# A change to a kernel

A Trainium2 kernel in raw Bass. Each change is traced through the code before it is run; then its result is given, and at the end why.

## The inputs

From the reference program:

~~~python
kernel_name = 'mk_early_fusion_d2_tok_img768_r4_d95af8'
~~~

The reference program's inputs, by name, type and shape:

~~~text
x: float32 [8, 3, 96, 96]
txt: float32 [8, 128, 192]
L0_tok_ln_w: float32 [3, 96, 96]
L0_tok_ln_b: float32 [3, 96, 96]
L0_tok_conv_w: float32 [3, 3, 1, 1]
L0_tok_conv_b: float32 [3]
L0_tok_proj_w: float32 [192, 768]
L0_tok_proj_b: float32 [192]
L0_tok_pos_emb: float32 [1, 36, 192]
L0_attn_qkv_w: float32 [576, 192]
L0_attn_qkv_b: float32 [576]
L0_attn_proj_w: float32 [192, 192]
L0_attn_proj_b: float32 [192]
L0_ffn_gate_w: float32 [16, 192]
L0_ffn_w1: float32 [16, 512, 192]
L0_ffn_w2: float32 [16, 192, 512]
L0_ffn_w3: float32 [16, 512, 192]
L0_ffn_sw1: float32 [1024, 192]
L0_ffn_sw2: float32 [192, 1024]
L0_ffn_sw3: float32 [1024, 192]
L1_attn_W_Q: float32 [12, 192, 64]
L1_attn_W_K: float32 [12, 192, 64]
L1_attn_W_V: float32 [12, 192, 64]
L1_attn_W_O: float32 [12, 64, 192]
L1_attn_b_Q: float32 [12, 64]
L1_attn_b_K: float32 [12, 64]
L1_attn_b_V: float32 [12, 64]
L1_attn_b_O: float32 [192]
L1_ffn_router_w: float32 [192, 8]
L1_ffn_w_gate: float32 [8, 192, 192]
L1_ffn_w_up: float32 [8, 192, 192]
L1_ffn_w_down: float32 [8, 192, 192]
L1_ffn_ws_gate: float32 [192, 768]
L1_ffn_ws_up: float32 [192, 768]
L1_ffn_ws_down: float32 [768, 192]
L1_ffn_sg_w: float32 [192, 1]
L1_ffn_sg_b: float32 [1]
~~~

## The kernel

This version passes the check below. Parts that the changes do not touch are left out, as marked.

~~~python
from contextlib import ExitStack
import concourse.bass as bass
from concourse import mybir
ALU = mybir.AluOpType
ACT = mybir.ActivationFunctionType
AX = mybir.AxisListType
F32 = mybir.dt.float32
BF16 = mybir.dt.bfloat16
I32 = mybir.dt.int32
U32 = mybir.dt.uint32
ds = bass.ds
B = 8
D = 192
KC = 96
NP = 36
TXT = 128
N = NP + TXT
P = N // 2
T = 2 * B
HEADS = 12
EPS = 1e-5
G = 3
PAIRS = HEADS // G
SLOTS = 128
ACCROSS = 11
# ... lines 26 to 29 left out
def layer_shapes(layer):
# ... lines 31 to 37 left out
    s.hidden = (512, 192)[layer]
    s.mc = (128, 96)[layer]
    s.shared = (1024, 768)[layer]
# ... lines 41 to 55 left out
    s.nch = s.hidden // s.mc
    s.sch = s.shared // 128
    s.s_jobs = s.sch // 2
    s.nt = (2 * B * N + s.e * (SLOTS - 1)) // SLOTS
    assert s.jobs % 4 == 0 and s.nt % 2 == 0
    return s
C_ID = 0
C_TRI = C_ID + 128
C_M0 = C_TRI + P
C_M1 = C_M0 + P
C_STEP = C_M1 + N
C_TILE = C_STEP + ACCROSS
C_DESC = [C_TILE + 36, C_TILE + 36 + 16]
C_BEF = [C_DESC[1] + 8, C_DESC[1] + 8 + 256]
C_ALL = C_BEF[1] + 64
def build(nc, a, out):
    L = [layer_shapes(0), layer_shapes(1)]
    with ExitStack() as ctx:
        def sb(name, shape, dt=F32):
            return ctx.enter_context(nc.sbuf_tensor(name, shape, dt))
        def sem(name):
            return ctx.enter_context(nc.semaphore(name))
        ps = ctx.enter_context(nc.psum_tensor("ps", [128, 8, 512], F32))
        RING, PSE, PSO, PSA = 0, 4, 6, 7
        H = sb("H", [P, T, D])
        XN = sb("XN", [P, T, D])
        XT = sb("XT", [KC, 2, B * N])
        consts = sb("consts", [128, C_ALL])
# ... lines 84 to 86 left out
        ones = sb("ones", [128, 128])
        zeros = sb("zeros", [128, 6 * D])
        half = sb("half", [128, 16])
        eps2 = sb("eps2", [P, 2])
        carrier = sb("carrier", [P, 2])
        wqk = sb("wqk", [KC + 1, 2, 2 * 768])
        wv = sb("wv", [KC + 1, 2, 768])
        wo = sb("wo", [128, 6, D])
        bo = sb("bo", [1, D])
        wr = sb("wr", [KC + 1, 2, 16])
        stats = sb("stats", [P, 2, 6])
        mv = sb("mv", [P, 2, 2])
        ve = sb("ve", [P, 2])
# ... lines 100 to 110 left out
        V = [sb(f"V{u}", [P, 2, 768]) for u in range(2)]
# ... lines 112 to 116 left out
        ET = [sb(f"ET{i}", [P, 2, N]) for i in range(2)]
        OT = sb("OT", [128, 6, N])
        LG = sb("LG", [P, T, 17])
        wg = sb("wg", [KC, 2, 1024])
        wu = sb("wu", [KC, 2, 1024])
        wd = sb("wd", [128, 8, D])
        sg = [sb(f"sg{i}", [128, 512]) for i in range(2)]
        gT = [sb(f"gT{i}", [128, 8, N]) for i in range(2)]
        w13_whole = [sb(f"w13_{i}", [128, 2, 1024]) for i in range(2)]
        w13 = [x[0:KC, :, :] for x in w13_whole]
        w2 = [sb(f"w2_{i}", [128, 4, D]) for i in range(2)]
        xs = [sb(f"xs{i}", [SLOTS, D]) for i in range(2)]
        xsT = [sb(f"xsT{i}", [KC, 2, SLOTS]) for i in range(2)]
        hg = [sb(f"hg{i}", [128, 4, SLOTS]) for i in range(2)]
# ... lines 131 to 141 left out
        chosen = sb("chosen", [P, T, E16])
# ... lines 143 to 149 left out
        last = sb("last", [P, E16])
        r_id = sb("r_id", [1, 36, E16])
        idf = sb("idf", [1, 36])
        expert = [sb(f"expert{i}", [1, 36], I32) for i in range(2)]
        pos = sb("pos", [P, T, E16])
        slotf = sb("slotf", [P, T])
        slot = [sb(f"slot{i}", [P, T], U32) for i in range(2)]
        alpha = sb("alpha", [P, T])
        first, second = (x[:, :, :].rearrange("p k n -> p (k n)") for x in w13_whole)
        xp = first[:, 0:B * 6 * NP].rearrange("p (b n) -> p b n", b=B)
        pf = second[:, 0:6 * D].rearrange("p (j d) -> p j d", j=6)
        at = 6 * D
# ... lines 162 to 175 left out
        Xs = [nc.dram_tensor(f"sorted_rows{i}", (L[i].nt * SLOTS, D), F32, kind="Internal").ap() for i in range(2)]
        Ys = [nc.dram_tensor(f"expert_out{i}", (L[i].nt * SLOTS, D), F32, kind="Internal").ap() for i in range(2)]
# ... lines 178 to 181 left out
        zero_fill = sem("zero_fill")
        stored = sem("stored")
        def layer_signals(i):
# ... lines 185 to 230 left out
            m.d_used = sem(f"d_used_L{i}")
            m.xs0 = sem(f"xs0_L{i}")
            m.xs1 = sem(f"xs1_L{i}")
            m.w13_0 = sem(f"w13_0_L{i}")
            m.w13_1 = sem(f"w13_1_L{i}")
            m.w2_0 = sem(f"w2_0_L{i}")
            m.w2_1 = sem(f"w2_1_L{i}")
            m.xs_T = sem(f"xs_T_L{i}")
            m.xsT_made = sem(f"xsT_made_L{i}")
            m.h_full = sem(f"h_full_L{i}")
            m.silu2 = sem(f"silu2_L{i}")
            m.hg_made = sem(f"hg_made_L{i}")
            m.y_full = sem(f"y_full_L{i}")
# ... lines 244 to 252 left out
        S = [layer_signals(0), layer_signals(1)]
        block = ctx.enter_context(nc.Block())
        def klen(c, s):
            return P if c.causal and s == 0 else N
        @block.sync
        def _(sp):
# ... lines 259 to 271 left out
            def load_shared(i):
                c, m = L[i], S[i]
                for dst, name in ((wg[:, :, 0:c.shared], "wg"), (wu[:, :, 0:c.shared], "wu"), (wd[:, 0:c.sch, :], "wd")):
                    sp.dma_start(dst, a[f"{name}{i}"]).then_inc(m.ld_shared, 16)
            def load_experts(i):
                c, m = L[i], S[i]
                sp.wait_ge(m.tile_ids, 1)
                def weights(j, u, first):
                    if not first:
                        sp.wait_ge(m.h_full, j - 1)
                    e = sp.value_load(expert[i][0:1, ds(j, 1)], min_val=0, max_val=c.e - 1)
                    sp.dma_start(w13[u][:, :, 0:2 * c.hidden], a[f"w13_{i}"][ds(e, 1)].rearrange("e p k n -> p (e k) n")).then_inc((m.w13_0, m.w13_1)[u], 16)
                    if not first:
                        sp.wait_ge(m.y_full, j - 1)
                    sp.dma_start(w2[u][0:c.mc, 0:c.nch, :], a[f"w2_{i}"][ds(e, 1)].rearrange("e p k n -> p (e k) n")).then_inc((m.w2_0, m.w2_1)[u], 16)
                def rows(j, u, first):
                    if not first:
                        sp.wait_ge(m.xs_T, j - 1)
                    sp.dma_start(xs[u][:], Xs[i][ds(j * SLOTS, SLOTS), :]).then_inc((m.xs0, m.xs1)[u], 16)
                for u in range(2):
                    weights(u, u, True)
                sp.wait_ge(m.scat, 16 * 2 * T)
                for u in range(2):
                    rows(u, u, True)
                with sp.Fori(1, c.nt // 2) as k:
                    for u in range(2):
                        rows(2 * k + u, u, False)
                        weights(2 * k + u, u, False)
            load_attention(0)
            sp.wait_ge(tk_mm, 1)
            sp.wait_ge(tk, 1 + B + 9)
            load_shared(0)
            sp.wait_ge(const_made, 3)
            for i in range(2):
                flat = Xs[i].rearrange("(p n) d -> p (n d)", p=128)
                w = flat.shape[1]
                step = 6 * D
                for o in range(0, w, step):
                    n = min(step, w - o)
                    sp.dma_start(flat[:, o:o + n], zeros[:, 0:n]).then_inc(zero_fill, 16)
            sp.wait_ge(S[0].router, B)
            load_attention(1)
# ... lines 314 to 323 left out
        def _(pe):
            def mm(o, l, r, start=True, stop=True):
                return nc.tensor.matmul(o, l, r, start=start, stop=stop, skip_group_check=True)
# ... lines 327 to 442 left out
                def route(b):
                    pe.wait_ge(m.xT2, b + 1)
                    for s in range(2):
                        o_ = ps[0:P, PSA, s * c.ew:(s + 1) * c.ew]
                        mm(o_, xT2[0:KC, 0, s * P:(s + 1) * P], wr[0:KC, 0, 0:c.ew], True, False)
                        x_ = mm(o_, xT2[:, 1, s * P:(s + 1) * P], wr[:, 1, 0:c.ew], False, True)
                    x_.then_inc(m.router, 1)
                def body(b, u, first, is_last):
                    if first:
                        for g in range(2):
                            for s in range(2):
                                scores(b, g, s, True)
                        turn_x(b + 1)
                    else:
                        pair(b - 1, 2, False, 1 - u, b, 0, False)
                        if not is_last:
                            turn_x(b + 1)
                        pair(b - 1, 3, False, 1 - u, b, 1, False)
                        out_project(b - 1)
                    pair(b, 0, first, u, b, 2, first)
                    pair(b, 1, first, u, b, 3, first)
                    if not first:
                        turn_x2(b - 1)
                    if not is_last:
                        project(b + 1, False)
                    if not first:
                        route(b - 1)
# ... lines 470 to 479 left out
                out_project(B - 1)
                turn_x2(B - 1)
                route(B - 1)
            def shared(i):
                c, m = L[i], S[i]
                def up(b, u, first):
                    for j in range(c.s_jobs):
                        if not (first and j < 2):
                            pe.wait_ge(m.gu_used, c.s_jobs * b + j - 1)
                        p = (u * c.s_jobs + j) % 2
                        for w, bank in ((wg, p), (wu, 2 + p)):
                            for n in range(2):
                                col = (2 * j + n) * 128
                                for k in range(2):
                                    x_ = mm(ps[:, bank, n * N:(n + 1) * N], w[:, k, col:col + 128],
                                            XT[:, k, ds(b * N, N)], k == 0, k == 1)
                        x_.then_inc(m.gu_full, 1)
                def down(b, u, first):
                    pe.wait_ge(m.gu_used, c.s_jobs * (b + 1))
                    for s in range(2):
                        if not first:
                            pe.wait_ge(m.d_used, 2 * b + s - 1)
                        for q in range(c.sch):
                            x_ = mm(ps[0:P, 4 + s, 0:D], gT[u][:, q, s * P:(s + 1) * P], wd[:, q, :], q == 0, q == c.sch - 1)
                        x_.then_inc(m.d_full, 1)
                pe.wait_ge(m.ld_shared, 16 * 3)
                pe.wait_ge(m.xT_saved, B)
                pe.wait_ge(m.logits, B)
                up(0, 0, True)
                pe.wait_ge(m.oh_made, 1)
                mm(ps[0:P, 6, 0:T * c.e], consts[0:P, C_TRI:C_TRI + P], chosen[:, :, 0:c.e])
                mm(ps[0:P, 7, 0:T * c.e], ones[0:P, 0:P], chosen[:, :, 0:c.e]).then_inc(m.rank, 1)
                up(1, 1, False)
                down(0, 0, True)
                with pe.Fori(1, B // 2) as k:
                    up(2 * k, 0, False)
                    down(2 * k - 1, 1, False)
                    up(2 * k + 1, 1, False)
                    down(2 * k, 0, False)
                down(B - 1, 1, False)
            def experts(i):
                c, m = L[i], S[i]
                def turn(j, u, k, first):
                    pe.wait_ge((m.xs0, m.xs1)[u], 16 * (k + 1))
                    if not first:
                        pe.wait_ge(m.xsT_made, j)
                    for n in range(2):
                        x_ = nc.tensor.transpose(ps[0:KC, 0, n * SLOTS:(n + 1) * SLOTS], xs[u][:, n * KC:(n + 1) * KC], ident)
                    x_.then_inc(m.xs_T, 1)
                def up(j, u, k, first):
                    pe.wait_ge((m.w13_0, m.w13_1)[u], 16 * (k + 1))
                    pe.wait_ge(m.xsT_made, j + 1)
                    if not first:
                        pe.wait_ge(m.hg_made, j - 1)
                    for w in range(2):
                        for n in range(c.nch):
                            col = w * c.hidden + n * c.mc
                            for q in range(2):
                                x_ = mm(ps[0:c.mc, 1 + 2 * w + u, n * SLOTS:(n + 1) * SLOTS], w13[u][:, q, col:col + c.mc],
                                        xsT[u][:, q, :], q == 0, q == 1)
                    x_.then_inc(m.h_full, 1)
                def down(j, u, k, first):
                    pe.wait_ge((m.w2_0, m.w2_1)[u], 16 * (k + 1))
                    pe.wait_ge(m.hg_made, j + 1)
                    if not first:
                        pe.wait_ge(m.y_copied, j - 1)
                    for n in range(c.nch):
                        x_ = mm(ps[:, 5 + u, 0:D], hg[u][0:c.mc, n, :], w2[u][0:c.mc, n, :], n == 0, n == c.nch - 1)
                    x_.then_inc(m.y_full, 1)
                pe.wait_ge(m.gu_used, c.s_jobs * B)
                pe.wait_ge(m.d_used, T)
                turn(0, 0, 0, True)
                up(0, 0, 0, True)
                turn(1, 1, 0, False)
                up(1, 1, 0, True)
                down(0, 0, 0, True)
                with pe.Fori(1, c.nt // 2) as k:
                    turn(2 * k, 0, k, False)
                    up(2 * k, 0, k, False)
                    down(2 * k - 1, 1, k - 1, False)
                    turn(2 * k + 1, 1, k, False)
                    up(2 * k + 1, 1, k, False)
                    down(2 * k, 0, k, False)
                down(c.nt - 1, 1, c.nt // 2 - 1, False)
            for i in range(2):
                if i:
                    pe.wait_ge(S[0].y_copied, L[0].nt)
                else:
                    pe.wait_ge(tk_done, 4)
                attention(i)
                shared(i)
                experts(i)
        @block.scalar
        def _(act):
            act.wait_ge(tk, 1 + B)
            for b in range(B):
                if b:
                    act.wait_ge(tk_sq, b)
                nc.scalar.activation(junk[:, :], xp[:, b, :], ACT.Square, accum_out=sq[:, b:b + 1]).then_inc(tk_sq, 1)
            def attention(i):
# ... lines 580 to 621 left out
                def body(b, u, first, second, is_last):
                    if not first:
                        copy_eT_2(b - 1, second)
                    if not is_last:
                        copy_xT(b + 1)
                    if not first:
                        copy_eT(b - 1, 3, False)
                        copy_out(b - 1, c.o_banks - 1, second)
                    exps(b, 0)
                    exps(b, 1)
                    copy_eT(b, 0, first)
                    exps(b, 2)
                    copy_eT(b, 1, first)
                    if not first:
                        copy_xT2(b - 1, second)
                    exps(b, 3)
                    if not first:
                        copy_logits(b - 1)
# ... lines 640 to 652 left out
            def route(i):
                c, m = L[i], S[i]
                act.wait_ge(m.r, 2)
                nc.scalar.activation(r_p[:, :, 0:c.e], r_q[:, :, 0:c.e], ACT.Exp).then_inc(m.r_exp, 1)
                if c.gate:
                    nc.scalar.activation(alpha[:, :], LG[:, :, c.e], ACT.Exp, scale=-1.0).then_inc(m.r_exp, 1)
            def shared(i):
                c, m = L[i], S[i]
                def body(b, u):
                    for j in range(c.s_jobs):
                        p = (u * c.s_jobs + j) % 2
                        act.wait_ge(m.gu_full, c.s_jobs * b + j + 1)
                        nc.scalar.activation(sg[p][:, 0:2 * N], ps[:, p, 0:2 * N], ACT.Silu).then_inc(m.silu, 1)
                with act.Fori(0, B // 2) as k:
                    body(2 * k, 0)
                    body(2 * k + 1, 1)
            def experts(i):
                c, m = L[i], S[i]
                w = c.nch * SLOTS
                def copy_x(j, u):
                    act.wait_ge(m.xs_T, j + 1)
                    nc.scalar.copy(xsT[u][:, :, :], ps[0:KC, 0, 0:2 * SLOTS].rearrange("p (k n) -> p k n", k=2)).then_inc(m.xsT_made, 1)
                def silu(j, u):
                    act.wait_ge(m.h_full, j + 1)
                    nc.scalar.activation(sg[u][0:c.mc, 0:w], ps[0:c.mc, 1 + u, 0:w], ACT.Silu).then_inc(m.silu2, 1)
                def copy_y(j, u, k, first):
                    act.wait_ge(m.y_full, j + 1)
                    if not first:
                        act.wait_ge((m.y_st0, m.y_st1)[u], 16 * k)
                    nc.scalar.copy(ys[u][:, :], ps[:, 5 + u, 0:D]).then_inc(m.y_copied, 1)
                    act.wait_ge(m.y_copied, j + 1)
                    act.dma_start(Ys[i][ds(j * SLOTS, SLOTS), :], ys[u][:, :]).then_inc((m.y_st0, m.y_st1)[u], 16)
                copy_x(0, 0)
                copy_x(1, 1)
                silu(0, 0)
                silu(1, 1)
                copy_y(0, 0, 0, True)
                copy_x(2, 0)
                silu(2, 0)
                copy_y(1, 1, 0, True)
                copy_x(3, 1)
                silu(3, 1)
                copy_y(2, 0, 1, False)
                with act.Fori(2, c.nt // 2) as k:
                    copy_x(2 * k, 0)
                    silu(2 * k, 0)
                    copy_y(2 * k - 1, 1, k - 1, False)
                    copy_x(2 * k + 1, 1)
                    silu(2 * k + 1, 1)
                    copy_y(2 * k, 0, k, False)
                copy_y(c.nt - 1, 1, c.nt // 2 - 1, False)
            for i in range(2):
                attention(i)
                route(i)
                shared(i)
                experts(i)
        @block.vector
        def _(dve):
            nc.vector.memset(ones[:, :], 1.0).then_inc(const_made, 1)
            nc.vector.memset(half[:, :], -0.5).then_inc(const_made, 1)
            nc.vector.memset(zeros[:, :], 0.0).then_inc(const_made, 1)
# ... lines 714 to 766 left out
            def carry_wait():
                nc.vector.tensor_copy(carrier[:, 1:2], carrier[:, 0:1])
# ... lines 769 to 845 left out
                def body(b, u, first, second, is_last, is_last2):
                    if not first:
                        normalise(b - 1, 3)
                    if not is_last:
                        norm_apply(b + 1, False)
                    maxima(b, 0)
                    maxima(b, 1)
                    normalise(b, 0)
                    if not first:
                        residual(b - 1)
                    maxima(b, 2)
                    normalise(b, 1)
                    if not first:
                        norm_apply2(b - 1, second)
                    if not is_last2:
                        norm_stats(b + 2)
                    maxima(b, 3)
                    normalise(b, 2)
                    if not is_last:
                        copy_proj(b + 1, 1 - u)
# ... lines 866 to 884 left out
            def route(i):
                c, m = L[i], S[i]
                E = c.e
                n = [0]
                def step(ins):
                    n[0] += 1
                    ins.then_inc(m.r, 1)
                def after():
                    dve.wait_ge(m.r, n[0])
                def over_e(x):
                    return x.unsqueeze(2).to_broadcast([P, T, E])
# ... lines 896 to 940 left out
                def assign_slots():
# ... lines 942 to 968 left out
                    step(nc.vector.tensor_reduce(idf[:, 0:c.nt], r_id[:, 0:c.nt, 0:E], AX.X, ALU.add))
                    after()
                    nc.vector.tensor_scalar(expert[i][:, 0:c.nt], idf[:, 0:c.nt], float(E - 1), None, ALU.min).then_inc(m.tile_ids, 1)
                    step(nc.vector.tensor_scalar(base[:, 0:E], base[:, 0:E], float(SLOTS), None, ALU.mult))
                    ps_, pf_ = pos[:, :, 0:E], before[:, z:z + T, 0:E]
                    step(nc.vector.tensor_tensor(ps_, rank, pf_, ALU.add))
                    after()
# ... lines 976 to 981 left out
                        after()
                        nc.vector.tensor_copy(slot[k][:, :], slotf[:, :]).then_inc(m.slots, 1)
                return assign_slots
            def shared(i, assign_slots):
                c, m = L[i], S[i]
                def products(b, u):
                    for j in range(c.s_jobs):
                        p = (u * c.s_jobs + j) % 2
                        dve.wait_ge(m.silu, c.s_jobs * b + j + 1)
                        nc.vector.tensor_tensor(gT[u][:, 2 * j:2 * j + 2, :], sg[p][:, 0:2 * N].rearrange("p (c n) -> p c n", c=2),
                                                ps[:, 2 + p, 0:2 * N].rearrange("p (c n) -> p c n", c=2), ALU.mult).then_inc(m.gu_used, 1)
                def add(b):
                    for s in range(2):
                        dve.wait_ge(m.d_full, 2 * b + s + 1)
                        h_ = H[:, ds(2 * b + s, 1), :].rearrange("p o d -> p (o d)")
                        if c.gate:
                            nc.vector.scalar_tensor_tensor(out=h_, in0=ps[0:P, 4 + s, 0:D], scalar=alpha[:, ds(2 * b + s, 1)], in1=h_,
                                                           op0=ALU.mult, op1=ALU.add).then_inc(m.d_used, 1)
                        else:
                            nc.vector.tensor_tensor(h_, ps[0:P, 4 + s, 0:D], h_, ALU.add).then_inc(m.d_used, 1)
                products(0, 0)
                assign_slots()
                products(1, 1)
                add(0)
                with dve.Fori(1, B // 2) as k:
                    products(2 * k, 0)
                    add(2 * k - 1)
                    products(2 * k + 1, 1)
                    add(2 * k)
                add(B - 1)
            def experts(i):
                c, m = L[i], S[i]
                w = c.nch * SLOTS
                def product(j, u):
                    dve.wait_ge(m.silu2, j + 1)
                    nc.vector.tensor_tensor(hg[u][0:c.mc, 0:c.nch, :], sg[u][0:c.mc, 0:w].rearrange("p (c n) -> p c n", c=c.nch),
                                            ps[0:c.mc, 3 + u, 0:w].rearrange("p (c n) -> p c n", c=c.nch), ALU.mult).then_inc(m.hg_made, 1)
                with dve.Fori(0, c.nt // 2) as k:
                    product(2 * k, 0)
                    product(2 * k + 1, 1)
            def combine(i):
                c, m = L[i], S[i]
                dve.wait_ge(m.d_used, T)
                for t in range(T):
                    dve.wait_ge((m.gath0, m.gath1, m.gath2, m.gath3)[t % 4], 32 * (t // 4 + 1))
                    for k in range(2):
                        if k:
                            dve.wait_ge(m.comb, 2 * t + 1)
                        nc.vector.scalar_tensor_tensor(out=H[:, t, :], in0=yg[t % 4][:, k, :], scalar=gate[k][:, t:t + 1], in1=H[:, t, :],
                                                       op0=ALU.mult, op1=ALU.add).then_inc(m.comb, 1)
                dve.wait_ge(m.comb, 2 * T)
            for i in range(2):
                attention(i)
                shared(i, route(i))
                experts(i)
                combine(i)
        @block.gpsimd
        def _(pool):
            pool.wait_ge(const_made, 5)
            pool.wait_ge(tk_rs, 1)
            nc.gpsimd.tensor_tensor(rs[:, :], vt[:, :], half[:, 0:B], ALU.pow).then_inc(tk_rs, 1)
            def attention(i):
                c, m = L[i], S[i]
                def power(b, mv_, ve_, rstd_, ready, chain, done):
                    pool.wait_ge(ready, 2 * b + 2)
                    nc.gpsimd.tensor_tensor(ve_[:, :], mv_[:, :, 1], eps2[:, :], ALU.add).then_inc(chain, 1)
                    pool.wait_ge(chain, b + 1)
                    nc.gpsimd.tensor_tensor(rstd_[:, :], ve_[:, :], half[0:P, 0:2], ALU.pow).then_inc(done, 1)
                def save(b):
                    pool.wait_ge(m.xn2, 2 * b + 2)
                    nc.gpsimd.tensor_copy(XN[:, ds(2 * b, 2), :], xn2[:, :, :]).then_inc(m.xn_saved, 1)
                    pool.wait_ge(m.xT2, b + 1)
                    nc.gpsimd.tensor_copy(XT[:, :, ds(b * N, N)], xT2[0:KC, :, :]).then_inc(m.xT_saved, 1)
                power(0, mv, ve, rstd, m.mvr, m.ve_c, m.rs)
                power(1, mv, ve, rstd, m.mvr, m.ve_c, m.rs)
                with pool.Fori(0, B - 2) as b:
                    power(b + 2, mv, ve, rstd, m.mvr, m.ve_c, m.rs)
                    power(b, mv2, ve2, rstd2, m.mv2r, m.ve2_c, m.rs2)
                    save(b)
                for b in (B - 2, B - 1):
                    power(b, mv2, ve2, rstd2, m.mv2r, m.ve2_c, m.rs2)
                    save(b)
            def scatter(i):
                m = S[i]
                pool.wait_ge(zero_fill, 16 * ((L[0].nt + 5) // 6 + (L[1].nt + 5) // 6))
                pool.wait_ge(m.slots, 2)
                pool.wait_ge(m.xn_saved, B)
                for t in range(T):
                    for k in range(2):
                        nc.gpsimd.indirect_dma_start(out=Xs[i], out_offset=bass.IndirectOffsetOnAxis(ap=slot[k][:, t:t + 1], axis=0),
                                                     in_=XN[:, t, :], in_offset=None).then_inc(m.scat, 16)
            def gather(i):
                c, m = L[i], S[i]
                pool.wait_ge(m.y_st0, 16 * (c.nt // 2))
                pool.wait_ge(m.y_st1, 16 * (c.nt // 2))
                for t in range(T):
                    if t >= 4:
                        pool.wait_ge(m.comb, 2 * (t - 3))
                    for k in range(2):
                        nc.gpsimd.indirect_dma_start(out=yg[t % 4][:, k, :], out_offset=None, in_=Ys[i],
                                                     in_offset=bass.IndirectOffsetOnAxis(ap=slot[k][:, t:t + 1], axis=0)).then_inc(
                                                         (m.gath0, m.gath1, m.gath2, m.gath3)[t % 4], 16)
            for i in range(2):
                attention(i)
                scatter(i)
                gather(i)
def _layouts(np, z):
# ... lines 1089 to 1116 left out
    flat = lambda n: z[n].transpose(1, 0, 2).reshape(D, 768)
# ... lines 1118 to 1122 left out
    rows = lambda w: w.reshape(2, KC, w.shape[1]).transpose(1, 0, 2)
    out["wg0"], out["wu0"] = rows(z["L0_ffn_sw1"].T), rows(z["L0_ffn_sw3"].T)
    out["wd0"] = z["L0_ffn_sw2"].T.reshape(8, 128, D).transpose(1, 0, 2)
    out["wg1"], out["wu1"] = rows(z["L1_ffn_ws_gate"]), rows(z["L1_ffn_ws_up"])
    out["wd1"] = z["L1_ffn_ws_down"].reshape(6, 128, D).transpose(1, 0, 2)
    both = np.concatenate([z["L0_ffn_w1"].transpose(0, 2, 1), z["L0_ffn_w3"].transpose(0, 2, 1)], axis=2)
    out["w13_0"] = both.reshape(16, 2, KC, 1024).transpose(0, 2, 1, 3)
    out["w2_0"] = z["L0_ffn_w2"].transpose(0, 2, 1).reshape(16, 4, 128, D).transpose(0, 2, 1, 3)
    both = np.concatenate([z["L1_ffn_w_gate"], z["L1_ffn_w_up"]], axis=2)
    out["w13_1"] = both.reshape(8, 2, KC, 384).transpose(0, 2, 1, 3)
    out["w2_1"] = z["L1_ffn_w_down"].reshape(8, 2, KC, D).transpose(0, 2, 1, 3)
    c = np.zeros((128, C_ALL), f)
    c[:, C_ID:C_ID + 128] = np.eye(128)
    c[0:P, C_TRI:C_TRI + P] = np.triu(np.ones((P, P)), 1)
    hidden = np.triu(np.ones((P, P)), 1) * -1e38
# ... lines 1138 to 1146 left out
def kernel(**inputs):
# ... lines 1148 to 1153 left out
    for name, v in _layouts(_np, {k: _np.asarray(v) for k, v in inputs.items()}).items():
        v = _np.ascontiguousarray(v)
        arrays[f"in_{name}"] = v
        args[name] = nc.dram_tensor(f"in_{name}", v.shape, _mybir.dt.from_np(v.dtype), kind="ExternalInput").ap()
    out = nc.dram_tensor("out_0_dram", (B, N, D), F32, kind="ExternalOutput").ap()
# ... lines 1159 to 1162 left out
~~~

## The check

Each version is built for the chip and then run in the instruction-level simulator with its race detector on. The run must end, and the outputs must be finite and agree with the reference within bounds. A version can fail by a data race, a semaphore race, a deadlock, NaN or inf, wrong values, a read of memory that it has not written, or a refusal by the build. The simulator fills memory that was never written with NaN and refuses most reads of bytes that still belong to an earlier tile. The race detector takes semaphore waits and drains, with what follows from them, as order. Queue order serves between TensorE's matmuls and transposes, except in the row-tile case below; on another engine it does not order a compute instruction's write after an earlier compute instruction's read, whatever the distance. It also counts as data races, when nothing orders them, two engines on one PSUM bank and 32-partition quadrant, reads included; two matmuls from different row tiles of one tiling mode into one bank and quadrant; and two Pool instructions in which different Q7 cores both read or both write the same 16 partitions, the cores being counted from each operand's start partition. A wait on an engine's compute instruction covers its earlier compute instructions. Most reads of SBUF or PSUM bytes last written under another tensor's name are refused, padding included.

## Change 1, to the kernel above

~~~diff
--- before.py
+++ after.py
@@ -57,6 +57,7 @@
     s.sch = s.shared // 128
     s.s_jobs = s.sch // 2
     s.nt = (2 * B * N + s.e * (SLOTS - 1)) // SLOTS
+    s.least_pairs = (2 * B * N + 2 * SLOTS - 1) // (2 * SLOTS)
     assert s.jobs % 4 == 0 and s.nt % 2 == 0
     return s
 C_ID = 0
@@ -122,8 +123,8 @@
         wd = sb("wd", [128, 8, D])
         sg = [sb(f"sg{i}", [128, 512]) for i in range(2)]
         gT = [sb(f"gT{i}", [128, 8, N]) for i in range(2)]
-        w13_whole = [sb(f"w13_{i}", [128, 2, 1024]) for i in range(2)]
-        w13 = [x[0:KC, :, :] for x in w13_whole]
+        w13_whole = [sb(f"w13_{i}", [128, 2, 2, 512]) for i in range(2)]
+        w13 = [x[0:KC, :, :, :] for x in w13_whole]
         w2 = [sb(f"w2_{i}", [128, 4, D]) for i in range(2)]
         xs = [sb(f"xs{i}", [SLOTS, D]) for i in range(2)]
         xsT = [sb(f"xsT{i}", [KC, 2, SLOTS]) for i in range(2)]
@@ -151,11 +152,14 @@
         r_id = sb("r_id", [1, 36, E16])
         idf = sb("idf", [1, 36])
         expert = [sb(f"expert{i}", [1, 36], I32) for i in range(2)]
+        r_np = sb("r_np", [1, 18])
+        npf = sb("npf", [1, 1])
+        more_pairs = [sb(f"more_pairs{i}", [1, 1], I32) for i in range(2)]
         pos = sb("pos", [P, T, E16])
         slotf = sb("slotf", [P, T])
         slot = [sb(f"slot{i}", [P, T], U32) for i in range(2)]
         alpha = sb("alpha", [P, T])
-        first, second = (x[:, :, :].rearrange("p k n -> p (k n)") for x in w13_whole)
+        first, second = (x[:, :, :, :].rearrange("p w k n -> p (w k n)") for x in w13_whole)
         xp = first[:, 0:B * 6 * NP].rearrange("p (b n) -> p b n", b=B)
         pf = second[:, 0:6 * D].rearrange("p (j d) -> p j d", j=6)
         at = 6 * D
@@ -231,12 +235,15 @@
             m.d_used = sem(f"d_used_L{i}")
             m.xs0 = sem(f"xs0_L{i}")
             m.xs1 = sem(f"xs1_L{i}")
-            m.w13_0 = sem(f"w13_0_L{i}")
-            m.w13_1 = sem(f"w13_1_L{i}")
+            m.w1_0 = sem(f"w1_0_L{i}")
+            m.w1_1 = sem(f"w1_1_L{i}")
+            m.w3_0 = sem(f"w3_0_L{i}")
+            m.w3_1 = sem(f"w3_1_L{i}")
             m.w2_0 = sem(f"w2_0_L{i}")
             m.w2_1 = sem(f"w2_1_L{i}")
             m.xs_T = sem(f"xs_T_L{i}")
             m.xsT_made = sem(f"xsT_made_L{i}")
+            m.gate_full = sem(f"gate_full_L{i}")
             m.h_full = sem(f"h_full_L{i}")
             m.silu2 = sem(f"silu2_L{i}")
             m.hg_made = sem(f"hg_made_L{i}")
@@ -275,25 +282,29 @@
                     sp.dma_start(dst, a[f"{name}{i}"]).then_inc(m.ld_shared, 16)
             def load_experts(i):
                 c, m = L[i], S[i]
-                sp.wait_ge(m.tile_ids, 1)
+                sp.wait_ge(m.tile_ids, 2)
                 def weights(j, u, first):
+                    e = sp.value_load(expert[i][0:1, ds(j, 1)], min_val=0, max_val=c.e - 1)
+                    if not first:
+                        sp.wait_ge(m.gate_full, j - 1)
+                    sp.dma_start(w13[u][:, 0, :, 0:c.hidden], a[f"we_gate{i}"][ds(e, 1)].rearrange("e p k n -> p (e k) n")).then_inc((m.w1_0, m.w1_1)[u], 16)
                     if not first:
                         sp.wait_ge(m.h_full, j - 1)
-                    e = sp.value_load(expert[i][0:1, ds(j, 1)], min_val=0, max_val=c.e - 1)
-                    sp.dma_start(w13[u][:, :, 0:2 * c.hidden], a[f"w13_{i}"][ds(e, 1)].rearrange("e p k n -> p (e k) n")).then_inc((m.w13_0, m.w13_1)[u], 16)
+                    sp.dma_start(w13[u][:, 1, :, 0:c.hidden], a[f"we_up{i}"][ds(e, 1)].rearrange("e p k n -> p (e k) n")).then_inc((m.w3_0, m.w3_1)[u], 16)
                     if not first:
                         sp.wait_ge(m.y_full, j - 1)
-                    sp.dma_start(w2[u][0:c.mc, 0:c.nch, :], a[f"w2_{i}"][ds(e, 1)].rearrange("e p k n -> p (e k) n")).then_inc((m.w2_0, m.w2_1)[u], 16)
+                    sp.dma_start(w2[u][0:c.mc, 0:c.nch, :], a[f"we_down{i}"][ds(e, 1)].rearrange("e p k n -> p (e k) n")).then_inc((m.w2_0, m.w2_1)[u], 16)
                 def rows(j, u, first):
                     if not first:
                         sp.wait_ge(m.xs_T, j - 1)
                     sp.dma_start(xs[u][:], Xs[i][ds(j * SLOTS, SLOTS), :]).then_inc((m.xs0, m.xs1)[u], 16)
+                pairs = sp.value_load(more_pairs[i][:, :], min_val=c.least_pairs - 2, max_val=c.nt // 2 - 2) + 2
                 for u in range(2):
                     weights(u, u, True)
                 sp.wait_ge(m.scat, 16 * 2 * T)
                 for u in range(2):
                     rows(u, u, True)
-                with sp.Fori(1, c.nt // 2) as k:
+                with sp.Fori(1, pairs) as k:
                     for u in range(2):
                         rows(2 * k + u, u, False)
                         weights(2 * k + u, u, False)
@@ -302,8 +313,8 @@
             sp.wait_ge(tk, 1 + B + 9)
             load_shared(0)
             sp.wait_ge(const_made, 3)
-            for i in range(2):
-                flat = Xs[i].rearrange("(p n) d -> p (n d)", p=128)
+            for part in (Xs[0], Xs[1], Ys[0][L[0].least_pairs * 2 * SLOTS:, :], Ys[1][L[1].least_pairs * 2 * SLOTS:, :]):
+                flat = part.rearrange("(p n) d -> p (n d)", p=128)
                 w = flat.shape[1]
                 step = 6 * D
                 for o in range(0, w, step):
@@ -480,7 +491,7 @@
                 out_project(B - 1)
                 turn_x2(B - 1)
                 route(B - 1)
-            def shared(i):
+            def shared(i, half_):
                 c, m = L[i], S[i]
                 def up(b, u, first):
                     for j in range(c.s_jobs):
@@ -492,7 +503,7 @@
                                 col = (2 * j + n) * 128
                                 for k in range(2):
                                     x_ = mm(ps[:, bank, n * N:(n + 1) * N], w[:, k, col:col + 128],
-                                            XT[:, k, ds(b * N, N)], k == 0, k == 1)
+                                            XT[:, k, b * N:(b + 1) * N], k == 0, k == 1)
                         x_.then_inc(m.gu_full, 1)
                 def down(b, u, first):
                     pe.wait_ge(m.gu_used, c.s_jobs * (b + 1))
@@ -502,21 +513,20 @@
                         for q in range(c.sch):
                             x_ = mm(ps[0:P, 4 + s, 0:D], gT[u][:, q, s * P:(s + 1) * P], wd[:, q, :], q == 0, q == c.sch - 1)
                         x_.then_inc(m.d_full, 1)
-                pe.wait_ge(m.ld_shared, 16 * 3)
-                pe.wait_ge(m.xT_saved, B)
-                pe.wait_ge(m.logits, B)
-                up(0, 0, True)
-                pe.wait_ge(m.oh_made, 1)
-                mm(ps[0:P, 6, 0:T * c.e], consts[0:P, C_TRI:C_TRI + P], chosen[:, :, 0:c.e])
-                mm(ps[0:P, 7, 0:T * c.e], ones[0:P, 0:P], chosen[:, :, 0:c.e]).then_inc(m.rank, 1)
-                up(1, 1, False)
-                down(0, 0, True)
-                with pe.Fori(1, B // 2) as k:
-                    up(2 * k, 0, False)
-                    down(2 * k - 1, 1, False)
-                    up(2 * k + 1, 1, False)
-                    down(2 * k, 0, False)
-                down(B - 1, 1, False)
+                if half_ == 0:
+                    pe.wait_ge(m.ld_shared, 16 * 3)
+                    pe.wait_ge(m.xT_saved, B)
+                    pe.wait_ge(m.logits, B)
+                    up(0, 0, True)
+                    pe.wait_ge(m.oh_made, 1)
+                    mm(ps[0:P, 6, 0:T * c.e], consts[0:P, C_TRI:C_TRI + P], chosen[:, :, 0:c.e])
+                    mm(ps[0:P, 7, 0:T * c.e], ones[0:P, 0:P], chosen[:, :, 0:c.e]).then_inc(m.rank, 1)
+                else:
+                    up(B // 2, 0, False)
+                for b in range(half_ * B // 2 + 1, (half_ + 1) * B // 2):
+                    up(b, b % 2, False)
+                    down(b - 1, (b - 1) % 2, b == 1)
+                down((half_ + 1) * B // 2 - 1, 1, False)
             def experts(i):
                 c, m = L[i], S[i]
                 def turn(j, u, k, first):
@@ -527,17 +537,16 @@
                         x_ = nc.tensor.transpose(ps[0:KC, 0, n * SLOTS:(n + 1) * SLOTS], xs[u][:, n * KC:(n + 1) * KC], ident)
                     x_.then_inc(m.xs_T, 1)
                 def up(j, u, k, first):
-                    pe.wait_ge((m.w13_0, m.w13_1)[u], 16 * (k + 1))
                     pe.wait_ge(m.xsT_made, j + 1)
                     if not first:
                         pe.wait_ge(m.hg_made, j - 1)
                     for w in range(2):
+                        pe.wait_ge(((m.w1_0, m.w1_1), (m.w3_0, m.w3_1))[w][u], 16 * (k + 1))
                         for n in range(c.nch):
-                            col = w * c.hidden + n * c.mc
                             for q in range(2):
-                                x_ = mm(ps[0:c.mc, 1 + 2 * w + u, n * SLOTS:(n + 1) * SLOTS], w13[u][:, q, col:col + c.mc],
+                                x_ = mm(ps[0:c.mc, 1 + 2 * w + u, n * SLOTS:(n + 1) * SLOTS], w13[u][:, w, q, n * c.mc:(n + 1) * c.mc],
                                         xsT[u][:, q, :], q == 0, q == 1)
-                    x_.then_inc(m.h_full, 1)
+                        x_.then_inc((m.gate_full, m.h_full)[w], 1)
                 def down(j, u, k, first):
                     pe.wait_ge((m.w2_0, m.w2_1)[u], 16 * (k + 1))
                     pe.wait_ge(m.hg_made, j + 1)
@@ -546,29 +555,36 @@
                     for n in range(c.nch):
                         x_ = mm(ps[:, 5 + u, 0:D], hg[u][0:c.mc, n, :], w2[u][0:c.mc, n, :], n == 0, n == c.nch - 1)
                     x_.then_inc(m.y_full, 1)
-                pe.wait_ge(m.gu_used, c.s_jobs * B)
-                pe.wait_ge(m.d_used, T)
+                def two_tiles(k, first):
+                    turn(2 * k, 0, k, False)
+                    up(2 * k - 1, 1, k - 1, first)
+                    down(2 * k - 2, 0, k - 1, first)
+                    turn(2 * k + 1, 1, k, False)
+                    up(2 * k, 0, k, False)
+                    down(2 * k - 1, 1, k - 1, first)
+                pairs = pe.value_load(more_pairs[i][:, :], min_val=c.least_pairs - 2, max_val=c.nt // 2 - 2) + 2
+                pe.wait_ge(m.gu_used, c.s_jobs * B // 2)
+                pe.wait_ge(m.d_used, B)
                 turn(0, 0, 0, True)
+                turn(1, 1, 0, False)
                 up(0, 0, 0, True)
-                turn(1, 1, 0, False)
-                up(1, 1, 0, True)
-                down(0, 0, 0, True)
-                with pe.Fori(1, c.nt // 2) as k:
-                    turn(2 * k, 0, k, False)
-                    up(2 * k, 0, k, False)
-                    down(2 * k - 1, 1, k - 1, False)
-                    turn(2 * k + 1, 1, k, False)
-                    up(2 * k + 1, 1, k, False)
-                    down(2 * k, 0, k, False)
-                down(c.nt - 1, 1, c.nt // 2 - 1, False)
+                two_tiles(1, True)
+                with pe.Fori(2, pairs) as k:
+                    two_tiles(k, False)
+                up(2 * pairs - 1, 1, pairs - 1, False)
+                down(2 * pairs - 2, 0, pairs - 1, False)
+                down(2 * pairs - 1, 1, pairs - 1, False)
+                pe.wait_ge(m.y_copied, 2 * pairs)
             for i in range(2):
                 if i:
-                    pe.wait_ge(S[0].y_copied, L[0].nt)
+                    pe.wait_ge(S[0].d_used, T)
                 else:
                     pe.wait_ge(tk_done, 4)
                 attention(i)
-                shared(i)
+                shared(i, 0)
+                pe.wait_ge(S[i].tile_ids, 2)
                 experts(i)
+                shared(i, 1)
         @block.scalar
         def _(act):
             act.wait_ge(tk, 1 + B)
@@ -656,24 +672,26 @@
                 nc.scalar.activation(r_p[:, :, 0:c.e], r_q[:, :, 0:c.e], ACT.Exp).then_inc(m.r_exp, 1)
                 if c.gate:
                     nc.scalar.activation(alpha[:, :], LG[:, :, c.e], ACT.Exp, scale=-1.0).then_inc(m.r_exp, 1)
-            def shared(i):
+            def shared(i, half_):
                 c, m = L[i], S[i]
                 def body(b, u):
                     for j in range(c.s_jobs):
                         p = (u * c.s_jobs + j) % 2
                         act.wait_ge(m.gu_full, c.s_jobs * b + j + 1)
                         nc.scalar.activation(sg[p][:, 0:2 * N], ps[:, p, 0:2 * N], ACT.Silu).then_inc(m.silu, 1)
-                with act.Fori(0, B // 2) as k:
+                with act.Fori(half_ * B // 4, (half_ + 1) * B // 4) as k:
                     body(2 * k, 0)
                     body(2 * k + 1, 1)
             def experts(i):
                 c, m = L[i], S[i]
                 w = c.nch * SLOTS
-                def copy_x(j, u):
+                def copy_x(j, u, first):
                     act.wait_ge(m.xs_T, j + 1)
+                    if not first:
+                        act.wait_ge(m.h_full, j - 1)
                     nc.scalar.copy(xsT[u][:, :, :], ps[0:KC, 0, 0:2 * SLOTS].rearrange("p (k n) -> p k n", k=2)).then_inc(m.xsT_made, 1)
                 def silu(j, u):
-                    act.wait_ge(m.h_full, j + 1)
+                    act.wait_ge(m.gate_full, j + 1)
                     nc.scalar.activation(sg[u][0:c.mc, 0:w], ps[0:c.mc, 1 + u, 0:w], ACT.Silu).then_inc(m.silu2, 1)
                 def copy_y(j, u, k, first):
                     act.wait_ge(m.y_full, j + 1)
@@ -682,30 +700,30 @@
                     nc.scalar.copy(ys[u][:, :], ps[:, 5 + u, 0:D]).then_inc(m.y_copied, 1)
                     act.wait_ge(m.y_copied, j + 1)
                     act.dma_start(Ys[i][ds(j * SLOTS, SLOTS), :], ys[u][:, :]).then_inc((m.y_st0, m.y_st1)[u], 16)
-                copy_x(0, 0)
-                copy_x(1, 1)
+                def two_tiles(k, first):
+                    copy_x(2 * k, 0, False)
+                    silu(2 * k - 1, 1)
+                    copy_y(2 * k - 2, 0, k - 1, first)
+                    copy_x(2 * k + 1, 1, False)
+                    silu(2 * k, 0)
+                    copy_y(2 * k - 1, 1, k - 1, first)
+                pairs = act.value_load(more_pairs[i][:, :], min_val=c.least_pairs - 2, max_val=c.nt // 2 - 2) + 2
+                copy_x(0, 0, True)
+                copy_x(1, 1, True)
                 silu(0, 0)
-                silu(1, 1)
-                copy_y(0, 0, 0, True)
-                copy_x(2, 0)
-                silu(2, 0)
-                copy_y(1, 1, 0, True)
-                copy_x(3, 1)
-                silu(3, 1)
-                copy_y(2, 0, 1, False)
-                with act.Fori(2, c.nt // 2) as k:
-                    copy_x(2 * k, 0)
-                    silu(2 * k, 0)
-                    copy_y(2 * k - 1, 1, k - 1, False)
-                    copy_x(2 * k + 1, 1)
-                    silu(2 * k + 1, 1)
-                    copy_y(2 * k, 0, k, False)
-                copy_y(c.nt - 1, 1, c.nt // 2 - 1, False)
+                two_tiles(1, True)
+                with act.Fori(2, pairs) as k:
+                    two_tiles(k, False)
+                silu(2 * pairs - 1, 1)
+                copy_y(2 * pairs - 2, 0, pairs - 1, False)
+                copy_y(2 * pairs - 1, 1, pairs - 1, False)
             for i in range(2):
                 attention(i)
                 route(i)
-                shared(i)
+                shared(i, 0)
+                act.wait_ge(S[i].tile_ids, 2)
                 experts(i)
+                shared(i, 1)
         @block.vector
         def _(dve):
             nc.vector.memset(ones[:, :], 1.0).then_inc(const_made, 1)
@@ -969,6 +987,11 @@
                     step(nc.vector.tensor_reduce(idf[:, 0:c.nt], r_id[:, 0:c.nt, 0:E], AX.X, ALU.add))
                     after()
                     nc.vector.tensor_scalar(expert[i][:, 0:c.nt], idf[:, 0:c.nt], float(E - 1), None, ALU.min).then_inc(m.tile_ids, 1)
+                    step(nc.vector.tensor_scalar(r_np[:, 0:c.nt // 2], consts[0:1, C_TILE:C_TILE + c.nt // 2], 2.0, last[0:1, E - 1:E], ALU.mult, ALU.is_lt))
+                    after()
+                    step(nc.vector.tensor_reduce(npf[:, :], r_np[:, 0:c.nt // 2], AX.X, ALU.add))
+                    after()
+                    nc.vector.tensor_scalar(more_pairs[i][:, :], npf[:, :], -2.0, None, ALU.add).then_inc(m.tile_ids, 1)
                     step(nc.vector.tensor_scalar(base[:, 0:E], base[:, 0:E], float(SLOTS), None, ALU.mult))
                     ps_, pf_ = pos[:, :, 0:E], before[:, z:z + T, 0:E]
                     step(nc.vector.tensor_tensor(ps_, rank, pf_, ALU.add))
@@ -982,7 +1005,7 @@
                         after()
                         nc.vector.tensor_copy(slot[k][:, :], slotf[:, :]).then_inc(m.slots, 1)
                 return assign_slots
-            def shared(i, assign_slots):
+            def shared(i, half_, assign_slots):
                 c, m = L[i], S[i]
                 def products(b, u):
                     for j in range(c.s_jobs):
@@ -999,42 +1022,51 @@
                                                            op0=ALU.mult, op1=ALU.add).then_inc(m.d_used, 1)
                         else:
                             nc.vector.tensor_tensor(h_, ps[0:P, 4 + s, 0:D], h_, ALU.add).then_inc(m.d_used, 1)
-                products(0, 0)
-                assign_slots()
-                products(1, 1)
-                add(0)
-                with dve.Fori(1, B // 2) as k:
-                    products(2 * k, 0)
-                    add(2 * k - 1)
-                    products(2 * k + 1, 1)
-                    add(2 * k)
-                add(B - 1)
-            def experts(i):
-                c, m = L[i], S[i]
-                w = c.nch * SLOTS
-                def product(j, u):
-                    dve.wait_ge(m.silu2, j + 1)
-                    nc.vector.tensor_tensor(hg[u][0:c.mc, 0:c.nch, :], sg[u][0:c.mc, 0:w].rearrange("p (c n) -> p c n", c=c.nch),
-                                            ps[0:c.mc, 3 + u, 0:w].rearrange("p (c n) -> p c n", c=c.nch), ALU.mult).then_inc(m.hg_made, 1)
-                with dve.Fori(0, c.nt // 2) as k:
-                    product(2 * k, 0)
-                    product(2 * k + 1, 1)
-            def combine(i):
-                c, m = L[i], S[i]
-                dve.wait_ge(m.d_used, T)
-                for t in range(T):
+                def combine(t):
                     dve.wait_ge((m.gath0, m.gath1, m.gath2, m.gath3)[t % 4], 32 * (t // 4 + 1))
                     for k in range(2):
                         if k:
                             dve.wait_ge(m.comb, 2 * t + 1)
+                        else:
+                            dve.wait_ge(m.d_used, t + 1)
                         nc.vector.scalar_tensor_tensor(out=H[:, t, :], in0=yg[t % 4][:, k, :], scalar=gate[k][:, t:t + 1], in1=H[:, t, :],
                                                        op0=ALU.mult, op1=ALU.add).then_inc(m.comb, 1)
-                dve.wait_ge(m.comb, 2 * T)
+                if half_ == 0:
+                    products(0, 0)
+                    assign_slots()
+                    for b in range(1, B // 2):
+                        products(b, b % 2)
+                        add(b - 1)
+                    add(B // 2 - 1)
+                else:
+                    products(B // 2, 0)
+                    for b in range(B // 2 + 1, B):
+                        products(b, b % 2)
+                        add(b - 1)
+                        for t in range(4 * (b - B // 2 - 1), 4 * (b - B // 2)):
+                            combine(t)
+                    add(B - 1)
+                    for t in range(T - 4, T):
+                        combine(t)
+                    dve.wait_ge(m.comb, 2 * T)
+            def experts(i):
+                c, m = L[i], S[i]
+                w = c.nch * SLOTS
+                def product(j, u):
+                    dve.wait_ge(m.h_full, j + 1)
+                    dve.wait_ge(m.silu2, j + 1)
+                    nc.vector.tensor_tensor(hg[u][0:c.mc, 0:c.nch, :], sg[u][0:c.mc, 0:w].rearrange("p (c n) -> p c n", c=c.nch),
+                                            ps[0:c.mc, 3 + u, 0:w].rearrange("p (c n) -> p c n", c=c.nch), ALU.mult).then_inc(m.hg_made, 1)
+                pairs = dve.value_load(more_pairs[i][:, :], min_val=c.least_pairs - 2, max_val=c.nt // 2 - 2) + 2
+                with dve.Fori(0, pairs) as k:
+                    product(2 * k, 0)
+                    product(2 * k + 1, 1)
             for i in range(2):
                 attention(i)
-                shared(i, route(i))
+                shared(i, 0, route(i))
+                dve.wait_ge(S[i].tile_ids, 2)
                 experts(i)
-                combine(i)
+                shared(i, 1, None)
         @block.gpsimd
         def _(pool):
             pool.wait_ge(const_made, 5)
@@ -1063,7 +1095,7 @@
                     save(b)
             def scatter(i):
                 m = S[i]
-                pool.wait_ge(zero_fill, 16 * ((L[0].nt + 5) // 6 + (L[1].nt + 5) // 6))
+                pool.wait_ge(zero_fill, 16 * sum((n + 5) // 6 for c in L for n in (c.nt, c.nt - 2 * c.least_pairs)))
                 pool.wait_ge(m.slots, 2)
                 pool.wait_ge(m.xn_saved, B)
                 for t in range(T):
@@ -1072,8 +1104,11 @@
                                                      in_=XN[:, t, :], in_offset=None).then_inc(m.scat, 16)
             def gather(i):
                 c, m = L[i], S[i]
-                pool.wait_ge(m.y_st0, 16 * (c.nt // 2))
-                pool.wait_ge(m.y_st1, 16 * (c.nt // 2))
+                pool.wait_ge(m.tile_ids, 2)
+                pairs = pool.value_load(more_pairs[i][:, :], min_val=c.least_pairs - 2, max_val=c.nt // 2 - 2) + 2
+                pool.wait_ge(m.y_st0, 16 * pairs)
+                pool.wait_ge(m.y_st1, 16 * pairs)
+                nc.gpsimd.tensor_tensor(ve[:, :], mv[:, :, 1], eps2[:, :], ALU.add).then_inc(m.ve_c, 1)
                 for t in range(T):
                     if t >= 4:
                         pool.wait_ge(m.comb, 2 * (t - 3))
@@ -1125,12 +1160,11 @@
     out["wd0"] = z["L0_ffn_sw2"].T.reshape(8, 128, D).transpose(1, 0, 2)
     out["wg1"], out["wu1"] = rows(z["L1_ffn_ws_gate"]), rows(z["L1_ffn_ws_up"])
     out["wd1"] = z["L1_ffn_ws_down"].reshape(6, 128, D).transpose(1, 0, 2)
-    both = np.concatenate([z["L0_ffn_w1"].transpose(0, 2, 1), z["L0_ffn_w3"].transpose(0, 2, 1)], axis=2)
-    out["w13_0"] = both.reshape(16, 2, KC, 1024).transpose(0, 2, 1, 3)
-    out["w2_0"] = z["L0_ffn_w2"].transpose(0, 2, 1).reshape(16, 4, 128, D).transpose(0, 2, 1, 3)
-    both = np.concatenate([z["L1_ffn_w_gate"], z["L1_ffn_w_up"]], axis=2)
-    out["w13_1"] = both.reshape(8, 2, KC, 384).transpose(0, 2, 1, 3)
-    out["w2_1"] = z["L1_ffn_w_down"].reshape(8, 2, KC, D).transpose(0, 2, 1, 3)
+    for name, k in (("we_gate0", "L0_ffn_w1"), ("we_up0", "L0_ffn_w3")):
+        out[name] = z[k].transpose(0, 2, 1).reshape(16, 2, KC, 512).transpose(0, 2, 1, 3)
+    out["we_down0"] = z["L0_ffn_w2"].transpose(0, 2, 1).reshape(16, 4, 128, D).transpose(0, 2, 1, 3)
+    for name, k in (("we_gate1", "L1_ffn_w_gate"), ("we_up1", "L1_ffn_w_up"), ("we_down1", "L1_ffn_w_down")):
+        out[name] = z[k].reshape(8, 2, KC, D).transpose(0, 2, 1, 3)
     c = np.zeros((128, C_ALL), f)
     c[:, C_ID:C_ID + 128] = np.eye(128)
     c[0:P, C_TRI:C_TRI + P] = np.triu(np.ones((P, P)), 1)
~~~

### Trace

1. The hunks in order.
 - `least_pairs` is added.
 - `w13` becomes [.,2,2,512], with its aliases. `r_np`, `npf` and `more_pairs` are new.
 - `w13_*` semaphores split into `w1_*` and `w3_*`; `gate_full` is new.
 - SP: waits for `tile_ids` 2, loads weights in three parts, loops to `pairs`. Zero fill gains the tails of `Ys`.
 - PE: `shared` is halved around `experts`, and `two_tiles` is new.
 - ACT: same split; `copy_x` gains an `h_full` wait and silu follows `gate_full`.
 - DVE: `more_pairs` arithmetic, split `shared` with `combine` inside, `product` waits on `h_full`.
 - Pool: new zero count, `value_load`, and one `tensor_tensor` on `ve`/`mv` in `gather`.
 - Host layouts of the weights.

2. Constants. N=164, so 2BN=2624 and `least_pairs`=2879//256=11. Layer 0 has nt=4656//128=36 (18 pairs), layer 1 has 3640//128=28 (14 pairs). `r_np` needs 18 columns and has 18. At least 21 tiles are used, giving 11 pairs, so `more_pairs` is at least 9, equal to `min_val`. The meaning of `last` and C_TILE is in left-out lines; `base` times SLOTS agrees with tile units.

3. Are the new DVE values read before they land? `step`/`after()` stand between `r_np`, `npf` and `more_pairs`. The last increments `tile_ids` to 2, and every `value_load` follows a wait for 2. This closes on those waits.

4. Zero fill. The parts have 36, 28, 14 and 6 tiles, which take 6+5+3+1=15 DMAs, and the Pool sum gives the same 15. `Ys` tails are zeroed before scatter; ACT writes them only after `y_full`, which follows rows, which follow `scat`. Ordered.

5. Weights. `w13[u][:, w, q, n*mc:(n+1)*mc]` reads what the two DMAs wrote, [96,2,hidden] each. Layer 0 reshapes to (16,2,96,512), layer 1 to (8,2,96,192). The flat aliases still have 2048 elements.

6. Expert pipeline, first trips. PE: turn0, turn1, up0, turn2, up1, down0, turn3, up2, down1. SP: rows2 needs `xs_T` 1. Weights2 needs `gate_full` 1, `h_full` 1 and, for w2, `y_full` 1 from down0. Rows3 comes next and turn3 follows down0. Weights3's w2 needs `y_full` 2 from down1, which uses weights1. ACT: copy_x0, copy_x1, silu0, copy_x2 (`h_full` 1), silu1, copy_y0, copy_x3 (`h_full` 2), silu2, copy_y1. No cycle appears.

7. A middle trip, k=2: turn4, up3, down2, turn5, up4, down3. Rows5 waits behind weights4, needing `y_full` 3 from down2, which precedes turn5. Last: up(2p-1) wants `w1_1` at 16p, and SP issued p loads per slot. This runs out evenly.

8. Reuse of buffers. up2 waits for `hg_made` 1, protecting banks 1 and 3 and `sg[0]`. product(2) waits for `h_full` 3, and up2 follows down0 on PE, so `hg[0]` is free. copy_x2's `h_full` 1 protects `xsT[0]`. `ys` waits for 16k. Gate banks 1/2 and up banks 3/4 are separate while silu starts early.

9. Bank changes between phases. Entering experts, `gu_used` is s_jobs*4 (16 or 12) and `d_used` 8, so banks 0 to 5 are free of DVE and ACT readers, and down(3) is done. Leaving, `y_copied` 2*pairs follows every silu, product and copy. Into layer 1, `S[0].d_used` T covers all adds. Bank parity in layer 1 at b=4: p=0 after p=1, as needed.

10. Shared loops. Half 0: up 0..3, down 0..3. Half 1: up 4..7, down 4..7. products(2) follows add(0), so `gT[0]` is free. Combines run 0-3, 4-7, 8-11, 12-15 with `d_used` t+1 first, and Pool's t=4 waits for `comb` 2, which needs only gathers already issued.

11. XT is now read after experts. Pool rewrites it in layer 1. Its gather passes `comb` 24, which DVE reaches after products(7), itself after `gu_full` of up(7). The reads are done.

12. `wg`, `wu` and `wd` are now read until after experts(0). The guard on `load_shared(1)` lies in the left-out SP lines, which the diff does not alter. An explicit wait there for the shared work would be enough; an order taken only from the old experts sequence would not. It cannot be decided.

13. The added Pool line: `nc.gpsimd.tensor_tensor(ve[:, :], mv[:, :, 1], eps2[:, :], ALU.add).then_inc(m.ve_c, 1)`. In layer 0 it raises `ve_c` from 8 to 9. The printed waits on that chain stop at b+1=8, and the unchanged code cannot wait for 9. Operands are legal SBUF ones. The old contents of `mv` are complete, and `ve`'s last pow was followed through `rs`.

14. What orders its read of `mv` before DVE's layer 1 statistics write `mv`? In attention each read is followed by `ve_c`/`rs` increments. Here the only successors are the indirect DMAs, whose `gath` semaphores DVE waits on. Those increments belong to DMAs and not to the tensor instruction. The kernel's own `pool.wait_ge(m.xn_saved, B)` before scatter and `act.wait_ge(m.y_copied, j + 1)` before a store treat issue of a DMA as no proof that earlier compute finished. The Trainium skill's GPSIMD reference likewise says a core may go on to the next Pool instruction while other cores are still working. So DVE can pass `gath`, reach `comb` 2T and write `mv` with no wait on this read.

15. The same instruction's write of `ve` meets layer 1's `power(0)`, again with no wait on `ve_c` 9. Its `mvr` wait depends on DVE, which has the same gap. The same cores serve the same partitions, so on a chip this is the weaker case.

16. Weighing. Values, counts and slot pipelines close, and no cycle is found. The open access is the `mv` read in `gather(0)` against the layer 1 statistics write, with the shared-weight reload as a second, unseen candidate. Both would be data races. A pass stays possible if a wait on a Pool-issued DMA is held to cover the Pool compute before it and the hidden SP lines wait explicitly. The forecast is a data race.

Verdict before the run: it fails with a data race (chance of passing: 42 in 100).

### Result

The version failed with a data race.

~~~text
RaceCondition: Single-core race (core 0)
WRITE(mv) without proper synchronization with prior op READ(mv) which is Pool instruction #87, but this WRITE is only synchronized with Pool instructions through #54.
Prior Instruction I-7515 :  PL TensorTensor wait:S[y_st1_L0]>=R[Pool_tmp_7511] out=[dt.float32@ve_set:[[2, 82], [1, 2]]] in=[dt.float32@mv_set+1:[[4, 82], [2, 2]], dt.float32@eps2_set:[[2, 82], [1, 2]]] op=AluOpType.add  update:S[ve_c_L0]++1
Current Instruction I-6239 : DVE BNStatsAggregate out=[dt.float32@mv_set:[[4, 82], [1, 2]]] in=[dt.float32@stats_set:[[12, 82], [1, 6]]]  update:S[mvr_L1]++1
~~~

## Trying a fix

Step 14 found it: Pool #87 (I-7515), `gather(0)`'s added `tensor_tensor`, reads `mv`, while DVE's layer 1 write (I-6239) is ordered only through Pool #54. Nothing printed uses its result, so removing the line supplies the cure and also ends step 15's `ve` write.

~~~diff
--- before.py
+++ after.py
@@ -1109,5 +1109,4 @@
                 pool.wait_ge(m.y_st0, 16 * pairs)
                 pool.wait_ge(m.y_st1, 16 * pairs)
-                nc.gpsimd.tensor_tensor(ve[:, :], mv[:, :, 1], eps2[:, :], ALU.add).then_inc(m.ve_c, 1)
                 for t in range(T):
                     if t >= 4:
~~~

With the line gone, the last Pool reads of `mv` are those in `power`, whose `ve_c` and `rs` chain is the one of the passing kernel, and `ve_c` ends at 8 again, the highest count printed code waits for. No count or space is added. The remaining risk is a fault that this one hid, above all the reload of `wg`, `wu` and `wd` for layer 1, whose guard is left out. A pass is likely. Chance of passing: 87 in 100.

The patched version passed the check.

The pass confirms that the removed line was the only thing the check objected to: counts, loops and slots hold without it. The patch cures the fault, since the read of `mv` and the write of `ve` are gone in both layers' `gather`, and it gives up only an addition whose result no printed line uses. It does not prove each remaining hunk alone, and the patched version was not run on a chip.

## Why change 1 failed

The deciding rule comes from the message: a wait on a Pool-issued DMA's completion does not cover Pool compute before that DMA that Pool has neither waited for nor drained. Before the change `gather` held no compute, and each `mv` read in `power` had its own `ve_c` increment and a later `rs` one.

The missing order is real in the check, and by the Trainium skill's GPSIMD reference a Q7 core may run ahead of the others. Yet in the printed code the value is dead: `power(0)` rewrites `ve` before its `pow`, each core following its own order on the same partitions. A late read would therefore spoil nothing used. As far as the printed lines show, the race would therefore change no output on a chip (inferred, not run).

The trace in hindsight. The forecast was right. Step 14 decided it by asking what orders the `mv` read before the layer 1 statistics and finding only DMA semaphores. Steps 4 and 11 hold as well: the zero fills are 6+5+3+1=15, and `comb` 24 does follow `products(7)`.

The result settles the doubt in step 16: a wait on a Pool-issued DMA does not cover the compute before it that Pool has neither waited for nor drained. Step 12 rested on left-out SP lines. The patched version leaves those lines as they were and passes, so in the check the reload of the shared weights is ordered, though how is not printed. The second access, step 15's write of `ve`, was not named by the message and went with the same line. Neither step 14 nor 15 noted that the value is dead.

To carry over. When a compute instruction is added on Pool before DMAs that Pool issues, list each buffer it reads or writes. Before another engine overwrites a buffer it reads, or reads or overwrites one it writes, find a wait on its own or a later Pool compute semaphore, or a drain with what follows from it. Unless Pool passes such a wait or drain before it issues the DMAs, their semaphores do not serve in the check, even if the result is never used.
